# A change to a kernel

A Trainium2 kernel in Tile for eight cores. Each change is traced through the code before it is run; then its result is given, and at the end why.

## The inputs

From the reference program:

~~~python
kernel_name = 'mk_early_fusion_d1_tok_img1024_r4_6d58b0'
~~~

The reference program's inputs, by name, type and shape, before any split over the cores:

~~~text
x: bfloat16 [64, 3, 96, 96]
txt: bfloat16 [64, 32, 256]
L0_tok_W: bfloat16 [256, 768]
L0_tok_b: bfloat16 [256]
L0_tok_cls_token: bfloat16 [1, 1, 256]
L0_tok_pos_embedding: bfloat16 [1, 37, 256]
L0_attn_Wqkv: bfloat16 [256, 768]
L0_attn_bqkv: bfloat16 [768]
L0_attn_Wout: bfloat16 [256, 256]
L0_attn_bout: bfloat16 [256]
L0_ffn_wg: bfloat16 [256, 8]
L0_ffn_w1: bfloat16 [8, 256, 1024]
L0_ffn_b1: bfloat16 [8, 1024]
L0_ffn_w2: bfloat16 [8, 1024, 256]
L0_ffn_b2: bfloat16 [8, 256]
~~~

## The kernel

This version passes the check below. Parts that the changes do not touch are left out, as marked.

~~~python
from itertools import islice
import concourse.bass as bass
import concourse.tile as tile
from concourse import mybir
from concourse.libnrt import TRN2_NUM_CORES_PER_NODE, PhysicalAddress, get_dma_mask_from_physical, logical_to_physical_core_id
from concourse.masks import make_identity
from concourse.kernels.custom_comms.mesh import tile_mesh_allgather_device
F32 = mybir.dt.float32
BF = mybir.dt.bfloat16
U32 = mybir.dt.uint32
ALU = mybir.AluOpType
ACTF = mybir.ActivationFunctionType
AX = mybir.AxisListType
NT = 552
NTP = 640
E = 8
C = 192
CA = 128
CB = C - CA
CAP = 1104.0
GROUPS = [list(range(8))]
NP = [128, 128, 108, 108, 80]
OFF = [0, 128, 256, 364, 472]
def input_shard_spec():
    s = (("core_a", "core_b", "hbm"), None, None)
    return {"x": s + (None,), "txt": s}
def kernel(tc, ins, outs):
# ... lines 28 to 33 left out
    with tc.sbuf_pool(name="const", bufs=1) as cp, tc.sbuf_pool(name="sb", bufs=1) as sb, \
            tc.tile_pool(name="dr", bufs=1, space=bass.MemoryType.DRAM) as dr, \
# ... lines 36 to 38 left out
        ET = mybir.EngineType
        ms = tc.manual_schedule(engines={ET.PE, ET.Activation, ET.DVE, ET.Pool})
        ms.__enter__()
        xs = [ea.tile([96, 768], BF, name=f"xs{c}") for c in range(3)]
        for c, eng in enumerate((nc.sync, nc.scalar, nc.sync)):
            eng.dma_start(out=xs[c][:], in_=x[:, c].rearrange("b (r s) w -> b r (s w)", s=8))
        Wn = ea.tile([128, 2, 768], BF, name="Wn")
        for c, eng in enumerate((nc.scalar, nc.sync)):
            eng.dma_start(out=Wn[:, c], in_=ins["L0_tok_W"][c * 128:c * 128 + 128, :])
        wg = sb.tile([128, 2, 8], BF, name="wg")
        V = ea.tile([40, 256], BF, name="V")
        nc.scalar.dma_start(out=V[0:37], in_=ins["L0_tok_pos_embedding"][0])
        T = ea.tile([128, 2, 256], BF, name="T")
# ... lines 52 to 55 left out
        Wqkv = ea.tile([128, 2, 768], BF, name="Wqkv")
# ... lines 57 to 59 left out
        bkv = ea.tile([1, 512], BF, name="bkv")
        nc.sync.dma_start(out=bkv[:], in_=bqkv[:, 256:768])
        Vb = ea.tile([33, 256], BF, name="Vb")
        nc.sync.dma_start(out=Vb[32:33], in_=bqkv[:, 0:256])
        nc.sync.dma_start(out=Vb[0:32], in_=ins["L0_ffn_b1"].rearrange("e (j d) -> (e j) d", j=4))
        boutB = ea.tile([128, 256], BF, name="boutB")
        nc.sync.dma_start(out=boutB[:], in_=ins["L0_attn_bout"][:].partition_broadcast(128))
        Wout = ea.tile([128, 2, 256], BF, name="Wout")
        nc.sync.dma_start(out=Wout[:], in_=ins["L0_attn_Wout"].rearrange("(c p) e -> p c e", p=128))
        b2 = sb.tile([128, E, 256], BF, name="b2")
        b2s = sb.tile([128, E // 2, 256], BF, name="b2s")
        w1 = [sb.tile([128, 2, 1024], BF, name=f"w1_{e}") for e in range(E)]
        w2 = [sb.tile([128, 8, 256], BF, name=f"w2_{e}") for e in range(E)]
# ... lines 73 to 81 left out
        def iota(ap, pattern, base, mult=0):
            gp.iota(ap, pattern=pattern, base=base, channel_multiplier=mult, allow_small_or_imprecise_dtypes=True)
        ones = cp.tile([128, 512], BF, name="ones")
        nc.vector.memset(ones[:], 1.0)
        S = ea.tile([39, 3, 128], BF, name="S")
        nc.vector.memset(S[:], 0.0)
        eps = cp.tile([128, 1], F32, name="eps")
        nc.vector.memset(eps[:], 1e-5)
        avgb = cp.tile([128, 128], BF, name="avgb")
        nc.vector.memset(avgb[:], 1.0 / 256)
        onesf = cp.tile([1, 128], F32, name="onesf")
        nc.vector.memset(onesf[:], 1.0)
        ident = cp.tile([128, 128], BF, name="ident")
        make_identity(nc, ident[:])
        origc = cp.tile([128, 5], F32, name="origc")
        pv = cp.tile([128, 4], F32, name="pv")
# ... lines 98 to 113 left out
        iota69 = cp.tile([128, 8], F32, name="iota69")
        iota(iota69[:], [[69, 8]], 0)
        def pick(ap, pattern, base):
            gp.affine_select(out=ap, in_=ap, pattern=pattern, compare_op=ALU.not_equal, fill=1.0, base=base,
                             channel_multiplier=1)
# ... lines 119 to 124 left out
        sel = cp.tile([128, 5, 8], F32, name="sel")
        sel2 = cp.tile([128, 5, 8], F32, name="sel2")
        def image_select():
            nc.vector.tensor_tensor(out=sel[:], in0=origc[:].unsqueeze(2).to_broadcast([128, 5, 8]),
                                    in1=iota69[:].unsqueeze(1).to_broadcast([128, 5, 8]), op=ALU.subtract)
            nc.vector.tensor_scalar(out=sel2[:], in0=sel[:], scalar1=69.0, scalar2=None, op0=ALU.is_lt)
            nc.vector.scalar_tensor_tensor(out=sel[:], in0=sel[:], scalar=0.0, in1=sel2[:], op0=ALU.is_ge, op1=ALU.mult)
        origr = cp.tile([128, 5, 128], F32, name="origr")
        L = cp.tile([128, 5, NTP], BF, name="L")
        U = cp.tile([128, 128], BF, name="U")
        iotaC = cp.tile([128, C], BF, name="iotaC")
        iota8 = cp.tile([128, 8], F32, name="iota8")
        iotap = cp.tile([128, 2], F32, name="iotap")
        rmask = cp.tile([128, 8, 8], F32, name="rmask")
        def routing_consts():
            gp.affine_select(out=U[:], in_=ones[:, 0:128], pattern=[[1, 128]], compare_op=ALU.is_gt, fill=0.0,
                             base=0, channel_multiplier=-1)
            iota(iotaC[:], [[1, C]], 0)
            iota(iota8[:], [[1, 8]], 0)
            for p0, p1, col, base in ((0, 128, 0, 0), (0, 64, 1, CA), (64, 128, 1, CA)):
                iota(iotap[p0:p1, col:col + 1], [[0, 1]], base, 1)
            gp.memset(rmask[:], 1.0)
            gp.affine_select(out=rmask[:], in_=rmask[:], pattern=[[1, 8], [-1, 8]], compare_op=ALU.is_gt,
                             fill=0.0, base=0, channel_multiplier=0)
        def origins():
            gp.memset(origr[:], 2000.0)
            iota(origr[:, 0:2, :].rearrange("p t (b n) -> p (t b) n", b=4), [[69, 8], [1, 32]], 37)
            for j, nb in enumerate((3, 3, 2)):
                iota(origr[:, 2 + j, 0:36 * nb].rearrange("p (b n) -> p b n", b=nb), [[69, nb], [1, 36]], 1 + 207 * j)
            iota(origr[:, 4, 72:80], [[69, 8]], 0)
        def build_L(tiles):
            for i in tiles:
                gp.tensor_scalar(out=L[:, i], in0=origr[:].rearrange("p j q -> p (j q)"), scalar1=origc[:, i:i + 1],
                                 scalar2=None, op0=ALU.is_gt)
        xq = ea.tile([96, 3, 6, 8, 16], BF, name="xq")
        xT = ea.tile([128, 3, 2, 344], BF, name="xT")
        gp.memset(xT[:, :, :, 288:344], 0.0)
        Wt = ea.tile([128, 6, 256], BF, name="Wt")
        VT = sb.tile([128, 2, 33], F32, name="VT")
        wgf = ea.tile([128, 2, 9], F32, name="wgf")
        nc.vector.memset(wgf[:, :, 8:9], 1.0 / 256)
        whl = ea.tile([128, 2, 18], BF, name="whl")
        Vt = ea.tile([128, 2, 40], BF, name="Vt")
        TT = ea.tile([128, 2, 2, 128], BF, name="TT")
        WoT = ea.tile([128, 2, 256], BF, name="WoT")
        Wg = ea.tile([128, 2, 9], BF, name="Wg")
        graw = ea.tile([128, 8, 18], F32, name="graw")
        gsum = ea.tile([128, 8, 9], F32, name="gsum")
        Wwhl = ea.tile([128, 6, 18], BF, name="Wwhl")
        Vwhl = ea.tile([39, 18], BF, name="Vwhl")
        Hs = ea.tile([128, 5, 9], F32, name="Hs")
        xnT = ea.tile([128, 2, NTP], BF, name="xnT")
        hres = ea.tile([128, 5, 256], F32, name="hres")
        kvw = ea.tile([128, 5, 256], BF, name="kvw")
        kn = sb.tile([128, 5], F32, name="kn")
        selrk = sb.tile([128, 5, 8], BF, name="selrk")
        qb = ea.tile([128, 2, NTP], BF, name="qb")
        sqq = ea.tile([128, 2, NTP], BF, name="sqq")
        qk = ea.tile([128, 2, NTP], BF, name="qk")
        nc.vector.memset(qk[:, :, 256:NTP], 0.0)
        h2 = sb.tile([128, 5, 256], F32, name="h2")
        tm = sb.tile([128, 5, 256], BF, name="tm")
        wk_cm = tc.sbuf_pool(name="wk", bufs=5)
        wk = wk_cm.__enter__()
        def rsqrt(out_, in_, bias=None):
            nc.scalar.activation(out=out_, in_=in_, func=ACTF.Ln, **({} if bias is None else {"bias": bias}))
            nc.scalar.activation(out=out_, in_=out_, func=ACTF.Exp, scale=-0.5)
        with tc.psum_pool(name="ps", bufs=8) as pp:
            def ps(shape, dt, nm):
                return pp.tile(shape, dt, name=nm, tag="ps")
            def warm(k):
                w = ps([128, 512], F32, "warm")
                for _ in range(k):
                    nc.tensor.matmul(w[:], lhsT=ones[:, 0:128], rhs=ones[:], start=True, stop=True)
            def x_transpose(c, eng):
                xps = ps([128, 6, 96], BF, "xps")
                for w in range(6):
                    nc.tensor.transpose(xps[:, w, :], xq[:, c, w].rearrange("r s q -> r (s q)"), ident[0:96, 0:96])
                eng(out=xT[:, c, :, 0:288].rearrange("p s (r w) -> p s r w", w=6), in_=xps[:].rearrange("p w (r s) -> p s r w", s=2))
            def w_transpose(c, h, eng):
                wps = ps([128, 3, 128], BF, "wps")
                for q in range(3):
                    nc.tensor.transpose(wps[:, q, :], Wn[:, c, (3 * h + q) * 128:(3 * h + q) * 128 + 128], ident[:])
                eng(out=Wt[:, 3 * h:3 * h + 3, c * 128:c * 128 + 128], in_=wps[:])
            hsrc = {0: T[:, 0, :], 1: T[:, 1, :]}
            st, mv, xn, kvp, qps = {}, {}, {}, {}, {}
            rsd = sb.tile([128, 5], F32, name="rsd")
            mvs = sb.tile([128, 5, 2], F32, name="mvs")
            nshift = sb.tile([128, 5], F32, name="nshift")
            def patches(j):
                hps = ps([128, 256], F32, "hps")
                nc.tensor.matmul(hps[:], lhsT=S[:, j, :], rhs=V[0:39], start=True, stop=False, skip_group_check=True)
                for q in range(6):
                    nc.tensor.matmul(hps[:], lhsT=xT[:, q // 2, q % 2, 108 * j:108 * j + 128], rhs=Wt[:, q, :],
                                     start=False, stop=(q == 5), skip_group_check=True)
                hsrc[2 + j] = hps[:]
            def ln_stats(i):
                st = wk.tile([128, 6], F32, name="st")
                nc.vector.bn_stats(out=st[:], in_=hsrc[i])
                mv[i] = mvs[:, i]
                nc.vector.bn_aggr(out=mv[i], in_=st[:])
            def ln_rs(i):
                rsqrt(rsd[:, i:i + 1], mv[i][:, 1:2], eps[:])
            def ln_xn(i):
                xn[i] = wk.tile([128, 256], BF, name="xn")
                nc.vector.tensor_scalar(out=xn[i][:], in0=hsrc[i], scalar1=mv[i][:, 0:1], scalar2=rsd[:, i:i + 1],
                                        op0=ALU.subtract, op1=ALU.mult)
            def ln_transpose(i, eng):
                tps = ps([128, 2, 128], BF, "tps")
                for c in range(2):
                    nc.tensor.transpose(tps[:, c, :], xn[i][:, c * 128:c * 128 + 128], ident[:])
                eng(out=xnT[:, :, i * 128:i * 128 + 128], in_=tps[:])
            def residual(i):
                nc.vector.tensor_tensor(out=hres[:, i], in0=hsrc[i], in1=boutB[:], op=ALU.add)
            def kv_pe(i):
                kvp[i] = ps([128, 512], F32, "kvp")
                nc.tensor.matmul(kvp[i][:], lhsT=ones[0:1, 0:128], rhs=bkv[:], start=True, stop=False)
                for c in range(2):
                    nc.tensor.matmul(kvp[i][:], lhsT=xnT[:, c, i * 128:i * 128 + 128], rhs=Wqkv[:, c, 256:768],
                                     start=False, stop=(c == 1))
            def kv_post(i):
                ks = wk.tile([128, 256], BF, name="ks")
                scopy(out=ks[:], in_=kvp[i][:, 0:256])
                junk = wk.tile([128, 256], BF, name="junk")
                nc.scalar.activation(out=junk[:], in_=ks[:], func=ACTF.Square, accum_out=kn[:, i:i + 1])
                nc.vector.tensor_tensor(out=kvw[:, i], in0=ks[:], in1=kvp[i][:, 256:512], op=ALU.mult)
            def rk(i0, i1, root=True):
                if root:
                    rsqrt(kn[:, i0:i1], kn[:, i0:i1])
                nc.vector.tensor_tensor(out=selrk[:, i0:i1], in0=sel[:, i0:i1],
                                        in1=kn[:, i0:i1].unsqueeze(2).to_broadcast([128, i1 - i0, 8]), op=ALU.mult)
            def q_pe(t0, t1):
                for m in range(2):
                    qps[m] = ps([128, t1 - t0], F32, "qps")
                    for c in range(2):
                        nc.tensor.matmul(qps[m][:], lhsT=Wqkv[:, c, m * 128:m * 128 + 128], rhs=xnT[:, c, t0:t1],
                                         start=(c == 0), stop=(c == 1))
            def q_post(t0, t1):
                nc.vector.tensor_scalar(out=qb[:, 0, t0:t1], in0=qps[0][:], scalar1=VT[:, 0, 32:33], scalar2=None, op0=ALU.add)
                nc.scalar.activation(out=qb[:, 1, t0:t1], in_=qps[1][:], func=ACTF.Identity, bias=VT[:, 1, 32:33])
                for m in range(2):
                    if t0:
                        nc.scalar.activation(out=sqq[:, 1 - m, t0:t1], in_=qb[:, 1 - m, t0:t1], func=ACTF.Square)
                    else:
                        nc.vector.tensor_tensor(out=sqq[:, m, t0:t1], in0=qb[:, m, t0:t1], in1=qb[:, m, t0:t1], op=ALU.mult)
            def halves(eng, out_, in_):
                eng.tensor_copy(out=out_[:, ..., 0:9], in_=in_)
                eng.tensor_tensor(out=out_[:, ..., 9:18], in0=in_, in1=out_[:, ..., 0:9], op=ALU.subtract)
            def gate_centre():
                gps = ps([128, 8], F32, "gps")
                for c in range(2):
                    nc.tensor.matmul(gps[:], lhsT=avgb[:], rhs=wg[:, c], start=(c == 0), stop=(c == 1))
                nc.vector.tensor_tensor(out=wgf[:, :, 0:8], in0=wg[:], in1=gps[:].unsqueeze(1).to_broadcast([128, 2, 8]), op=ALU.subtract)
                halves(nc.vector, whl, wgf[:])
            def gate_transposes():
                vtp = ps([128, 2, 40], BF, "vtp")
                ttp = ps([128, 2, 2, 128], BF, "ttp")
                for c in range(2):
                    nc.tensor.transpose(vtp[:, c], V[:, c * 128:c * 128 + 128], ident[0:40, 0:40])
                for c in range(2):
                    for t in range(2):
                        nc.tensor.transpose(ttp[:, c, t], T[:, t, c * 128:c * 128 + 128], ident[:])
                yield
                scopy(out=Vt[:], in_=vtp[:])
                scopy(out=TT[:], in_=ttp[:])
                yield
            def gate_weights():
                gw = ps([128, 8, 18], F32, "gw")
                def g(out_, lhs, c, first=False):
                    nc.tensor.matmul(out_, lhsT=lhs, rhs=whl[:, c], start=first, stop=(c == 1), skip_group_check=True)
                for q in range(6):
                    for c in range(2):
# ... lines 297 to 299 left out
                for c in range(2):
                    g(gw[0:39, 7], Vt[:, c, 0:39], c)
                yield
                parts = ((slice(0, 128), slice(0, 7)), (slice(0, 39), slice(7, 8)))
                for p, k in parts:
                    vcopy(out=graw[p, k], in_=gw[p, k])
                yield
                for p, k in parts:
                    gp.tensor_tensor(out=gsum[p, k], in0=graw[p, k, 0:9], in1=graw[p, k, 9:18], op=ALU.add)
                halves(gp, Wwhl, gsum[:, 0:6])
                halves(gp, Vwhl, gsum[0:39, 7])
                yield
            def wout_transposes():
                wotp = ps([128, 2, 256], BF, "wotp")
                for c in range(2):
                    for m in range(2):
                        nc.tensor.transpose(wotp[:, c, m * 128:m * 128 + 128], Wout[:, m, c * 128:c * 128 + 128], ident[:])
                yield
                vcopy(out=WoT[:], in_=wotp[:])
                yield
            def wout_gate():
                w2p = ps([128, 2, 9], F32, "w2p")
                for m in range(2):
                    for c in range(2):
                        for h in range(2):
                            nc.tensor.matmul(w2p[:, m], lhsT=WoT[:, c, m * 128:m * 128 + 128], rhs=whl[:, c, 9 * h:9 * h + 9],
                                             start=(m == 0 and c == 0 and h == 0), stop=(c == 1 and h == 1), skip_group_check=True)
                vcopy(out=Wg[:], in_=w2p[:])
# ... lines 328 to 382 left out
            gws = gate_weights()
            next(gws)
            ln_xn(3)
            ln_stats(4)
            ln_rs(4)
            residual(2)
            kv_pe(1)
            ln_transpose(3, scopy)
            ln_xn(4)
            next(gws)
            next(gws)
            routing_consts()
            kv_post(0)
            residual(3)
            kv_pe(2)
            ln_transpose(4, scopy)
            wots = wout_transposes()
            next(wots)
            next(wots)
            residual(4)
            kv_post(1)
            vcopy(out=VT[:], in_=vps[:, :, 0:33])
            nc.vector.tensor_scalar(out=nshift[:], in0=mvs[:, :, 0], scalar1=-1.0, scalar2=None, op0=ALU.mult)
            rk(0, 2)
            q_pe(0, 256)
            kv_post(2)
            kv_pe(3)
            wout_gate()
            kv_pe(4)
            kv_post(3)
            q_post(0, 256)
            q_pe(256, 640)
            kv_post(4)
            rsqrt(kn[:, 2:5], kn[:, 2:5])
            Hps = gate_residual()
            q_post(256, 640)
            rk(2, 5, False)
            warm(1)
            kvT = ps([128, 2, 8], F32, "kvT")
            for c in range(2):
                for i in range(5):
                    nc.tensor.matmul(kvT[:, c, :], lhsT=kvw[0:NP[i], i, c * 128:c * 128 + 128], rhs=selrk[0:NP[i], i],
                                     start=(i == 0 and c == 0), stop=(i == 4), skip_group_check=True)
            kvs = sb.tile([128, 2, 8], BF, name="kvs")
            vcopy(out=kvs[:], in_=kvT[:])
            def times_kv(eng, c, t0, b0, nb, n):
                f = lambda a: a[:, c, t0:t0 + nb * n].rearrange("p (b n) -> p b n", b=nb)
                eng.tensor_tensor(out=f(qk), in0=f(qb), in1=kvs[:, c, b0:b0 + nb].unsqueeze(2).to_broadcast([128, nb, n]), op=ALU.mult)
            for t0, b0, nb, n in ((0, 0, 8, 32), (256, 0, 3, 36), (384, 3, 3, 36), (512, 6, 2, 36), (584, 0, 8, 1)):
                for c in range(2):
                    times_kv(gp if t0 and c else nc.vector, c, t0, b0, nb, n)
            nc.vector.tensor_tensor(out=Hs[:], in0=Hps[:, :, 0:9], in1=gsum[:, 6:7].to_broadcast([128, 5, 9]), op=ALU.add)
            warm(2)
            qnp = ps([128, 5], F32, "qnp")
            for j in range(5):
                for c in range(2):
                    nc.tensor.matmul(qnp[:, j:j + 1], lhsT=sqq[:, c, j * 128:j * 128 + 128], rhs=ones[:, 0:1],
                                     start=(j == 0 and c == 0), stop=(c == 1), skip_group_check=True)
            rq = sb.tile([128, 5], F32, name="rq")
            rsqrt(rq[:], qnp[:])
            ops_ = {}
            lgp = ps([128, 5, 9], F32, "lgp")
            for i in range(5):
                ops_[i] = ps([128, 256], F32, "ops_")
                for c in range(2):
                    nc.tensor.matmul(ops_[i][:], lhsT=qk[:, c, i * 128:i * 128 + 128], rhs=Wout[:, c, :], start=(c == 0), stop=(c == 1))
                for c in range(2):
                    nc.tensor.matmul(lgp[:, i], lhsT=qk[:, c, i * 128:i * 128 + 128], rhs=Wg[:, c], start=(i == 0 and c == 0),
                                     stop=(c == 1), skip_group_check=True)
            warm(8)
            var = sb.tile([128, 5], F32, name="var")
            rs2 = sb.tile([128, 5], F32, name="rs2")
            def second(i):
                nc.vector.scalar_tensor_tensor(out=h2[:, i], in0=ops_[i][:], scalar=rq[:, i:i + 1], in1=hres[:, i], op0=ALU.mult, op1=ALU.add)
                junk = wk.tile([128, 256], BF, name="junk")
                nc.scalar.activation(out=junk[:], in_=h2[:, i], func=ACTF.Square, bias=nshift[:, i:i + 1], accum_out=var[:, i:i + 1])
            lg9 = sb.tile([128, 5, 9], F32, name="lg9")
            second(0)
            nc.vector.tensor_tensor(out=Hs[:], in0=Hps[:, :, 9:18], in1=Hs[:], op=ALU.add)
            second(1)
            second(2)
            nc.vector.tensor_tensor(out=lg9[:], in0=lgp[:], in1=rq[:].unsqueeze(2).to_broadcast([128, 5, 9]), op=ALU.mult)
            second(3)
            nc.vector.tensor_tensor(out=lg9[:], in0=lg9[:], in1=Hs[:], op=ALU.add)
            second(4)
            mx = sb.tile([128, 5, 8], F32, name="mx")
            ix = sb.tile([128, 5, 8], U32, name="ix")
            for i in range(5):
                nc.vector.max(out=mx[:, i, :], in_=lg9[:, i, 0:8])
            dm = sb.tile([128, 5], F32, name="dm")
            nc.vector.tensor_tensor(out=dm[:], in0=lg9[:, :, 8], in1=nshift[:], op=ALU.add)
            for i in range(5):
                nc.vector.max_index(out=ix[:, i, :], in_max=mx[:, i, :], in_values=lg9[:, i, 0:8])
            nc.vector.tensor_tensor(out=dm[:], in0=dm[:], in1=dm[:], op=ALU.mult)
            nmean = sb.tile([128, 5], F32, name="nmean")
            nc.vector.tensor_scalar(out=nmean[:], in0=lg9[:, :, 8], scalar1=-1.0, scalar2=None, op0=ALU.mult)
            M = sb.tile([128, 5, 2, 8], BF, name="M")
            nc.vector.tensor_tensor(out=M[:], in0=iota8[:].unsqueeze(1).unsqueeze(1).to_broadcast([128, 5, 2, 8]),
                                    in1=ix[:, :, 0:2].unsqueeze(3).to_broadcast([128, 5, 2, 8]), op=ALU.is_equal)
            nc.vector.scalar_tensor_tensor(out=var[:], in0=var[:], scalar=1.0 / 256, in1=dm[:], op0=ALU.mult, op1=ALU.subtract)
            rsqrt(rs2[:], var[:], eps[:])
            Ms = sb.tile([128, 5, 8], BF, name="Ms")
            nc.vector.tensor_tensor(out=Ms[:], in0=M[:, :, 0], in1=M[:, :, 1], op=ALU.add)
            rps = ps([128, 5, 8], F32, "rps")
            for i in range(5):
                nc.tensor.matmul(rps[:, i, :], lhsT=U[:], rhs=Ms[:, i], start=(i == 0), stop=(i == 0), skip_group_check=True)
            for i in range(4):
                for j in range(i + 1, 5):
                    nc.tensor.matmul(rps[:, j, :], lhsT=ones[0:NP[i], 0:128], rhs=Ms[0:NP[i], i], start=False, stop=(i == j - 1), skip_group_check=True)
            Mf = M[:].rearrange("p i k e -> p i (k e)")
            cps = ps([128, 16], F32, "cps")
            for i in range(5):
                nc.tensor.matmul(cps[:], lhsT=ones[0:NP[i], 0:128], rhs=Mf[0:NP[i], i], start=(i == 0), stop=(i == 4))
            warm(4)
            big = sb.tile([128, 5, 8], F32, name="big")
            nc.vector.tensor_scalar(out=big[:], in0=Ms[:], scalar1=-1000.0, scalar2=1000.0, op0=ALU.mult, op1=ALU.add)
            nm = sb.tile([128, 5], F32, name="nm")
            nc.vector.tensor_tensor(out=nm[:], in0=nmean[:], in1=rs2[:], op=ALU.mult)
            def normed(eng, i):
                eng.tensor_scalar(out=tm[:, i], in0=h2[:, i], scalar1=nmean[:, i:i + 1], scalar2=rs2[:, i:i + 1], op0=ALU.add, op1=ALU.mult)
            build_L((4,))
            normed(gp, 2)
            normed(gp, 1)
            normed(nc.vector, 0)
            for i in range(3, 5):
                nc.scalar.activation(out=tm[:, i], in_=h2[:, i], func=ACTF.Identity, scale=rs2[:, i:i + 1], bias=nm[:, i:i + 1])
            dl = sb.tile([128, 5, 8], F32, name="dl")
            nc.vector.tensor_tensor(out=dl[:], in0=mx[:], in1=mx[:, :, 0:1].to_broadcast([128, 5, 8]), op=ALU.subtract)
            sp = sb.tile([128, 5, 8], F32, name="sp")
            nc.vector.tensor_tensor(out=sp[:], in0=rps[:], in1=big[:], op=ALU.add)
            nc.vector.tensor_tensor(out=dl[:], in0=dl[:], in1=rs2[:].unsqueeze(2).to_broadcast([128, 5, 8]), op=ALU.mult)
            mine = sb.tile([1, 16], F32, name="mine")
            nc.scalar.copy(out=mine[:], in_=cps[0:1])
            every = sb.tile([1, 8, 16], F32, name="every")
            tile_mesh_allgather_device(tc, every[:], mine[:], "R p f -> S p R f", replica_groups=GROUPS)
            sp_b = sb.tile([128, 5, 8], BF, name="sp_b")
            nc.scalar.copy(out=sp_b[:], in_=sp[:])
            ex = sb.tile([128, 5, 8], F32, name="ex")
            nc.scalar.activation(out=ex[:], in_=dl[:], func=ACTF.Exp)
            first_gelu = sb.tile([1, 1], F32, name="first_gelu")
            nc.scalar.activation(out=first_gelu[:], in_=ex[0:1, 0, 0:1], func=ACTF.Gelu)
            Pe = {}
            def build_P(e):
                Pe[e] = pPool.tile([128, 5, C], BF, name="P")
                for i in range(5):
                    nc.vector.tensor_scalar(out=Pe[e][:, i, :], in0=iotaC[:], scalar1=sp[:, i, e:e + 1], scalar2=None, op0=ALU.is_equal)
            build_P(0)
        wk_cm.__exit__(None, None, None)
        ea_cm.__exit__(None, None, None)
        with tc.psum_pool(name="ps2", bufs=1) as pp, tc.psum_pool(name="ps3", bufs=2) as pq, \
                tc.sbuf_pool(name="ff", bufs=2) as ff, tc.sbuf_pool(name="hP", bufs=4) as hP, \
                tc.sbuf_pool(name="tP", bufs=1) as tP, \
                tc.sbuf_pool(name="fin", bufs=1) as fin:
            def misc(shape):
                return pp.tile(shape, F32, name="misc", tag="misc")
            accs = [pp.tile([128, 2, 256], F32, name=f"acc{b}") for b in range(3)]
            def acc(j, n=128):
                return accs[j % 3][0:n, j // 3, :]
            rows = [128, 128, 128, 128, 40]
            spans = [((0, 4), (37, 69), 0, 0), ((4, 8), (37, 69), 1, 0), ((0, 3), (1, 37), 2, 0), ((3, 6), (1, 37), 3, 0),
                     ((6, 8), (1, 37), 4, 0), ((0, 8), (0, 1), 4, 72)]
            hg = fin.tile([128, 5, 256], F32, name="hg")
            def residual_in_order():
                hd = dr.tile([NT, 256], F32, name="hd")
                hv = hd[:].rearrange("(b t) d -> b t d", b=8)
                for (b0, b1), (t0, t1), i, p in spans:
                    nc.sync.dma_start(out=hv[b0:b1, t0:t1], in_=h2[p:p + (b1 - b0) * (t1 - t0), i])
                nc.sync.dma_start(out=hg[:, 0:4], in_=hd[0:512].rearrange("(i p) d -> p i d", p=128))
                nc.sync.dma_start(out=hg[0:40, 4], in_=hd[512:NT])
            def in_order(out_, lo, hi):
                ov = out_[:, 0:NT].rearrange("p (b t) -> p b t", b=8)
                for eng, o, i, b in ((vcopy, ov[:, :, 37:69], lo[:, 0:256], 8), (vcopy, ov[:, 0:3, 1:37], lo[:, 256:364], 3),
                                     (scopy, ov[:, 3:8, 1:37], hi[:, 0:180], 5), (scopy, ov[:, :, 0:1], hi[:, 180:188], 8)):
                    eng(out=o, in_=i.rearrange("p (b t) -> p b t", b=b))
            rank = sb.tile([128, 5, 2, 8], F32, name="rank")
            build_P(1)
            xg, hTs, yA, yC, PA, PC = {}, {}, {}, {}, {}, {}
            def mm(*a, **k):
                return lambda: nc.tensor.matmul(*a, **k)
            def gather(e):
                xps = pp.tile([128, 2, C], F32, name="xps")
                xg[e] = ff.tile([128, 2, C], BF, name="xg")
                for c in range(2):
                    for i in range(5):
                        yield mm(xps[:, c, :], lhsT=tm[0:NP[i], i, c * 128:c * 128 + 128], rhs=Pe[e][0:NP[i], i, :],
                                 start=(i == 0), stop=(i == 4))
                yield lambda: nc.vector.tensor_copy(out=xg[e][:], in_=xps[:])
            def layer1(e, hc):
                if hc == 0:
                    hTs[e] = hP.tile([128, 8, C], BF, name="hT")
                hps = pq.tile([128, C], F32, name="hps")
                for c in range(2):
                    nc.tensor.matmul(hps[:], lhsT=w1[e][:, c, hc * 128:hc * 128 + 128], rhs=xg[e][:, c, :],
                                     start=(c == 0), stop=(c == 1))
                r = e * 4 + hc // 2
                nc.scalar.activation(out=hTs[e][:, hc, :], in_=hps[:], func=ACTF.Gelu, bias=VT[:, hc % 2, r:r + 1])
            def layer2_own(e):
                yps = pp.tile([128, 256], F32, name="yps", tag="yps")
                for hc in range(8):
                    yield mm(yps[:], lhsT=hTs[e][:, hc, 0:CA], rhs=w2[e][:, hc, :], start=(hc == 0), stop=(hc == 7))
                yA[e] = sb.tile([128, 256], BF, name=f"yA{e}")
                yield lambda: nc.vector.tensor_tensor(out=yA[e][:], in0=yps[:], in1=b2[:, e], op=ALU.add)
            def layer2_shared(p):
                yps = misc([128, 2, 128])
                def f():
                    for d in range(2):
                        for c in range(2):
                            for hc in range(8):
                                nc.tensor.matmul(yps[:, c, 64 * d:64 * d + 64], lhsT=w2[2 * p + d][:, hc, c * 128:c * 128 + 128],
                                                 rhs=hTs[2 * p + d][:, hc, CA:C], start=(d == 0 and c == 0 and hc == 0),
                                                 stop=(hc == 7), skip_group_check=True)
                yield f
                yT = ff.tile([128, 2, 128], BF, name="yT")
                yield lambda: scopy(out=yT[:], in_=yps[:])
                tps = pp.tile([128, 256], BF, name="misc", tag="misc")
                def turn():
                    for c in range(2):
                        nc.tensor.transpose(tps[:, c * 128:c * 128 + 128], yT[:, c], ident[:])
                yield turn
                yC[p] = sb.tile([128, 256], BF, name=f"yC{p}")
                yield lambda: nc.vector.tensor_tensor(out=yC[p][:], in0=tps[:], in1=b2s[:, p], op=ALU.add)
            def select(PT, p0, p1, col, e):
                nc.vector.scalar_tensor_tensor(out=PT[p0:p1, 0:NT], in0=spB[p0:p1, e, 0:NT], scalar=iotap[p0:p1, col:col + 1],
                                               in1=gB[p0:p1, e, 0:NT], op0=ALU.is_equal, op1=ALU.mult)
            def combine(PT, y, tiles=range(5), first=False):
                for i in tiles:
                    yield mm(acc(i), lhsT=PT[:, 128 * i:128 * i + 128], rhs=y[:], start=first and i < 2, stop=False, skip_group_check=True)
            PTs = {k: tP.tile([128, NTP], BF, name=f"PT{i}") for i, k in enumerate([*range(8), *(("s", p) for p in range(4))])}
            for t in PTs.values():
                nc.gpsimd.memset(t[:, NT:NTP], 0.0)
            def select_own(e):
                yield lambda: select(PTs[e], 0, 128, 0, e)
            def pool_select_own(e):
                gp.tensor_scalar(out=PTs[e][:, 0:NT], in0=spB[:, e, 0:NT], scalar1=iotap[:, 0:1], scalar2=None, op0=ALU.is_equal)
                gp.tensor_tensor(out=PTs[e][:, 0:NT], in0=PTs[e][:, 0:NT], in1=gB[:, e, 0:NT], op=ALU.mult)
            def select_shared(p):
                yield lambda: select(PTs["s", p], 0, 64, 1, 2 * p)
                yield lambda: select(PTs["s", p], 64, 128, 1, 2 * p + 1)
            def combine_own(e):
                yield from combine(PTs[e], yA[e])
            def combine_shared(p):
                yield from combine(PTs["s", p], yC[p])
            def run(*gens):
                for g in gens:
                    for f in g:
                        f()
            def row_bcast(src, nm, res):
                sbf = src
                rowT = sb.tile([8, NTP], BF, name=nm + "T")
                nc.gpsimd.memset(rowT[:, NT:NTP], 0.0)
                tps = [misc([8, 364]), pp.tile([8, 188], F32, name="yps", tag="yps")]
                def f():
                    for i in range(5):
                        h, a = i // 3, OFF[i] - OFF[i // 3 * 3]
                        nc.tensor.matmul(tps[h][:, a:a + NP[i]], lhsT=sbf[0:NP[i], i], rhs=ident[0:NP[i], 0:NP[i]],
                                         start=(i % 3 == 0), stop=True, skip_group_check=True)
                    in_order(rowT, tps[0], tps[1])
                yield f
                dd = dr.tile([8, NT], BF, name=nm + "D")
                nc.sync.dma_start(out=dd[:], in_=rowT[:, 0:NT])
                bb = sb.tile([128, E, NT], BF, name=nm + "B")
                for e0, e1 in ((0, 2), (2, 8)):
                    nc.sync.dma_start(out=bb[:, e0:e1].rearrange("p e t -> p (e t)"),
                                      in_=dd[e0:e1].rearrange("e t -> (e t)").partition_broadcast(128))
                res.append((rowT, bb))
            spr, gr = [], []
            run(gather(0))
            rows_sp = row_bcast(sp_b, "sp", spr)
            next(rows_sp)()
            kps = accs[2][:, 1, 0:80].rearrange("p (j f) -> p j f", j=5)
            def residuals():
                for j in range(5):
                    for i in range(5):
                        yield mm(kps[:, j, :], lhsT=L[0:NP[i], i, j * 128:j * 128 + 128], rhs=Mf[0:NP[i], i],
                                 start=(i == 0 and j == 0), stop=(i == 4), skip_group_check=True)
            def step(e, n, *gens):
                rest = (f for g in gens for f in g)
                for hc in range(8):
                    layer1(e, hc)
                    for _ in range(n * hc // 8, n * (hc + 1) // 8):
                        f = next(rest, None)
                        if f is not None:
                            f()
                for f in rest:
                    f()
            def result(j, out_):
                nc.vector.tensor_tensor(out=out_, in0=acc(j, rows[j]), in1=hg[0:rows[j], j], op=ALU.add)
            def extra_unit(e, base):
                so, P, Pg, xo, hT, y, PT = extra
                nc.vector.tensor_scalar(out=so[:, 0:5], in0=sp[:, :, e], scalar1=float(base), scalar2=None, op0=ALU.subtract)
                vcopy(out=so[:, 5:10], in_=g[:, :, e])
                for i in range(5):
                    nc.vector.tensor_scalar(out=P[:, i, 0:128], in0=iotaC[:, 0:128], scalar1=so[:, i:i + 1], scalar2=None, op0=ALU.is_equal)
                    nc.vector.tensor_scalar(out=Pg[:, i, 0:128], in0=iotaC[:, 0:128], scalar1=so[:, i:i + 1],
                                            scalar2=so[:, 5 + i:6 + i], op0=ALU.is_equal, op1=ALU.mult)
                xps = pp.tile([128, 2, C], F32, name="xps")
                for c in range(2):
                    for i in range(5):
                        nc.tensor.matmul(xps[:, c, 0:128], lhsT=tm[0:NP[i], i, c * 128:c * 128 + 128],
                                         rhs=P[0:NP[i], i, 0:128], start=(i == 0), stop=(i == 4))
                nc.vector.tensor_copy(out=xo[:, :, 0:128], in_=xps[:, :, 0:128])
                for hc in range(8):
                    hps = pq.tile([128, C], F32, name="hps")
                    for c in range(2):
                        nc.tensor.matmul(hps[:, 0:128], lhsT=w1[e][:, c, hc * 128:hc * 128 + 128], rhs=xo[:, c, 0:128],
                                         start=(c == 0), stop=(c == 1))
                    r = e * 4 + hc // 2
                    nc.scalar.activation(out=hT[:, hc, 0:128], in_=hps[:, 0:128], func=ACTF.Gelu, bias=VT[:, hc % 2, r:r + 1])
                yps = pp.tile([128, 256], F32, name="yps", tag="yps")
                for hc in range(8):
                    nc.tensor.matmul(yps[:], lhsT=hT[:, hc, 0:128], rhs=w2[e][:, hc, :], start=(hc == 0), stop=(hc == 7))
                nc.vector.tensor_tensor(out=y[:], in0=yps[:], in1=b2[:, e], op=ALU.add)
                pps = [misc([128, 364]), pp.tile([128, 188], F32, name="yps", tag="yps")]
                for i in range(5):
                    a = OFF[i] - OFF[i // 3 * 3]
                    nc.tensor.matmul(pps[i // 3][:, a:a + NP[i]], lhsT=Pg[0:NP[i], i, 0:128], rhs=ident[0:NP[i], 0:NP[i]],
                                     start=(i % 3 == 0), stop=True, skip_group_check=True)
                in_order(PT, pps[0], pps[1])
                run(combine(PT, y))
            def delayed(fn):
                yield fn
            ev = sb.tile([128, 8, 16], F32, name="ev")
            def capacity():
                evp = misc([128, 128])
                nc.tensor.matmul(evp[:], lhsT=onesf[:], rhs=every[:].rearrange("p r f -> p (r f)"), start=True, stop=True)
                scopy(out=ev[:].rearrange("p r f -> p (r f)"), in_=evp[:])
                evm = sb.tile([128, 8, 24], F32, name="evm")
                gp.tensor_tensor(out=evm[:, :, 0:16], in0=ev[:], in1=mymask[:].unsqueeze(2).to_broadcast([128, 8, 16]), op=ALU.mult)
                gp.tensor_copy(out=evm[:, :, 16:24], in_=ev[:, :, 0:8])
                for h in (4, 2, 1):
                    gp.tensor_tensor(out=evm[:, 0:h], in0=evm[:, 0:h], in1=evm[:, h:2 * h], op=ALU.add)
                gp.tensor_tensor(out=evm[:, 0, 8:16], in0=evm[:, 0, 8:16], in1=evm[:, 0, 16:24], op=ALU.add)
                gk = sb.tile([128, 5, 2, 8], F32, name="gk")
                gp.tensor_tensor(out=gk[:], in0=rank[:], op=ALU.add,
                                 in1=evm[:, 0, 0:16].rearrange("p (k e) -> p k e", k=2).unsqueeze(1).to_broadcast([128, 5, 2, 8]))
                gp.tensor_scalar(out=gk[:], in0=gk[:], scalar1=CAP, scalar2=None, op0=ALU.is_lt)
                gp.tensor_tensor(out=gk[:], in0=gk[:], in1=Mg[:], op=ALU.mult)
                g = sb.tile([128, 5, 8], BF, name="g")
                gp.tensor_tensor(out=g[:], in0=gk[:, :, 0], in1=gk[:, :, 1], op=ALU.add)
                return g
            def largest_count():
                cnt = sb.tile([1, 8, 8], F32, name="cnt")
                nc.vector.tensor_tensor(out=cnt[:], in0=ev[0:1, :, 0:8], in1=ev[0:1, :, 8:16], op=ALU.add)
                nc.vector.tensor_reduce(out=cnt[:, 0, 0:1], in_=cnt[:].rearrange("p r e -> p (r e)"), axis=AX.X, op=ALU.max)
                nc.vector.tensor_copy(out=cnti[:], in_=cnt[:, 0, 0:1])
            def cap_gen():
                gl.append(capacity())
                yield lambda: None
            allo = [fin.tile([rows[j], 8, 256], BF, name=f"allo{j}") for j in range(5)]
            cnti = sb.tile([1, 1], mybir.dt.int32, name="cnti")
            gl = []
            step(0, 37, gather(1), delayed(lambda: build_P(2)), rows_sp, residuals())
            spB = spr[0][1]
            mymask = cp.tile([128, 8], F32, name="mymask")
            nc.vector.tensor_copy(out=mymask[:], in_=rmask[:].rearrange("p q r -> p (q r)")[:, bass.ds(pid * 8, 8)])
            vcopy(out=rank[:].rearrange("p i k e -> p i (k e)"), in_=kps)
            build_P(3)
            z = sb.tile([128, 5], F32, name="z")
            nc.vector.tensor_reduce(out=z[:], in_=ex[:], axis=AX.X, op=ALU.add)
            s2 = sb.tile([128, 5], F32, name="s2")
            nc.vector.tensor_reduce(out=s2[:], in_=ex[:, :, 0:2], axis=AX.X, op=ALU.add)
            nc.vector.scalar_tensor_tensor(out=s2[:], in0=z[:], scalar=1e-9, in1=s2[:], op0=ALU.mult, op1=ALU.max)
            nc.vector.reciprocal(out=s2[:], in_=s2[:])
            gv = sb.tile([128, 5, 2], F32, name="gv")
            nc.vector.tensor_tensor(out=gv[:], in0=ex[:, :, 0:2], in1=s2[:].unsqueeze(2).to_broadcast([128, 5, 2]), op=ALU.mult)
            Mg = sb.tile([128, 5, 2, 8], F32, name="Mg")
            gp.tensor_tensor(out=Mg[:], in0=M[:], in1=gv[:].unsqueeze(3).to_broadcast([128, 5, 2, 8]), op=ALU.mult)
            step(1, 20, gather(2), layer2_own(0))
            build_P(4)
            ga = gather(3)
            sh = layer2_shared(0)
            step(2, 25, islice(ga, 3), cap_gen(), ga, islice(sh, 2), layer2_own(1), sh)
            g = gl[0]
            for j in range(5):
                gp.memset(allo[j][:, 1:8], 0.0)
            ga = gather(4)
            build_P(5)
            step(3, 21, islice(ga, 6), row_bcast(g, "g", gr), ga, layer2_own(2))
            gB = gr[0][1]
            for e in (3, 5, 6, 7):
                pool_select_own(e)
            residual_in_order()
            largest_count()
            build_P(6)
            sh1 = layer2_shared(1)
            step(4, 28, gather(5), islice(sh1, 2), select_own(0), layer2_own(3), sh1, select_own(1), select_shared(0))
            build_P(7)
            most = nc.values_load(cnti[0:1, 0:1], min_val=0, max_val=2 * NT)
            def part(p, tiles):
                yield from combine(PTs[p], yC[p[1]] if isinstance(p, tuple) else yA[p], tiles, p == 0)
            first, others = (0,), (1, 2, 3, 4)
            step(5, 25, gather(6), part(0, first), select_own(2), layer2_own(4), part(1, first), select_shared(1))
            step(6, 26, gather(7), part(("s", 0), first), select_own(4), layer2_own(5),
                 part(2, first), select_shared(2), part(3, first))
            sh2 = layer2_shared(2)
            step(7, 18, part(("s", 1), first), islice(sh2, 2), select_shared(3), layer2_own(6), sh2,
                 part(4, first), part(5, first))
            sh3 = layer2_shared(3)
            run(islice(sh3, 2), part(("s", 2), first), layer2_own(7), part(6, first), sh3)
            late = (0, 1, ("s", 0), 2, 3, ("s", 1), 4, 5, ("s", 2), 6)
            for j in range(5):
                for p in (late if j else ()) + (7, ("s", 3)):
                    run(part(p, (j,)))
                result(j, allo[j][:, 0])
            ms.__exit__(None, None, None)
            with tc.collective(replica_groups=GROUPS, shared_outs=[a[:, 1:8] for a in allo], sems=5) as cc:
                for arm in tc.SwitchCoreId([mybir.EngineType.Pool], n=TRN2_NUM_CORES_PER_NODE):
                    r = arm.logical % 8
                    dst = logical_to_physical_core_id(arm.logical - r)
                    if r:
                        pa = PhysicalAddress.from_phys(dst)
                        for j in range(5):
                            cc.remote_dma(allo[j][:, r], allo[j][:, 0], remote_sem=cc.sems[j], pid=pa.pnc, routing_id=pa.rid,
                                          dma_engine_mask=get_dma_mask_from_physical(arm.pa.phys, dst))
                    else:
                        cc.wait_entry_barrier(synchronizes=[a[:, 1:8] for a in allo])
                        inc = sum(bin(get_dma_mask_from_physical(logical_to_physical_core_id(arm.logical + s), dst)).count("1")
                                  for s in range(1, 8))
                        for j in range(5):
                            cc.wait_inc(cc.sems[j], inc, acquire=[allo[j][:, 1:8]])
            of = out.rearrange("(r b) t d -> (b t) r d", r=8)
            def store(j):
                nc.sync.dma_start(out=of[128 * j:128 * j + rows[j]], in_=allo[j][:])
            with tc.If(rank_id < 1, preferred_fallthrough_block=True):
                for j in range(5):
                    store(j)
            extra = [fin.tile([128] + sh, dt, name=f"extra{i}") for i, (sh, dt) in enumerate(
                (([10], F32), ([5, 128], BF), ([5, 128], BF), ([2, 128], BF), ([8, 128], BF), ([256], BF), ([NTP], BF)))]
            nc.gpsimd.memset(extra[-1][:, NT:NTP], 0.0)
            with tc.If(most > C, preferred_fallthrough_block=False):
                for e in range(E):
                    extra_unit(e, C)
                with tc.If(most > C + 128):
                    for e in range(E):
                        extra_unit(e, C + 128)
                        extra_unit(e, C + 256)
                for j in range(5):
                    again = fin.tile([rows[j], 256], BF, name=f"again{j}")
                    result(j, again[:])
                    tile_mesh_allgather_device(tc, allo[j][:], again[:], "R p f -> S p R f", replica_groups=GROUPS, stream="again")
                    store(j)
~~~

## The check

Each version is built for the chip and then run in the instruction-level simulator with its race detector on. The run must end, and the outputs must be finite and agree with the reference within bounds. A version can fail by a data race, a semaphore race, a deadlock, NaN or inf, wrong values, a read of memory that it has not written, or a refusal by the build. The simulator fills memory that was never written with NaN and refuses most reads of bytes that still belong to an earlier tile. Tile gives a tile its slot at its first write; tiles of one tag take their slots in the order in which the code first writes them, while other ready work may be reordered; a deadlock over slots is found when the kernel is built.

## Change 1, to the kernel above

~~~diff
--- before.py
+++ after.py
@@ -584,14 +584,15 @@
                 yield lambda: nc.vector.tensor_tensor(out=yA[e][:], in0=yps[:], in1=b2[:, e], op=ALU.add)
             def layer2_shared(p):
                 yps = misc([128, 2, 128])
-                def f():
-                    for d in range(2):
+                def f(ds):
+                    for d in ds:
                         for c in range(2):
                             for hc in range(8):
                                 nc.tensor.matmul(yps[:, c, 64 * d:64 * d + 64], lhsT=w2[2 * p + d][:, hc, c * 128:c * 128 + 128],
                                                  rhs=hTs[2 * p + d][:, hc, CA:C], start=(d == 0 and c == 0 and hc == 0),
                                                  stop=(hc == 7), skip_group_check=True)
-                yield f
+                yield lambda: f((0,))
+                yield lambda: f((1,))
                 yT = ff.tile([128, 2, 128], BF, name="yT")
                 yield lambda: scopy(out=yT[:], in_=yps[:])
                 tps = pp.tile([128, 256], BF, name="misc", tag="misc")
@@ -751,7 +752,7 @@
             build_P(4)
             ga = gather(3)
             sh = layer2_shared(0)
-            step(2, 25, islice(ga, 3), cap_gen(), ga, islice(sh, 2), layer2_own(1), sh)
+            step(2, 26, islice(ga, 3), cap_gen(), ga, islice(sh, 3), layer2_own(1), sh)
             g = gl[0]
             for j in range(5):
                 gp.memset(allo[j][:, 1:8], 0.0)
@@ -765,24 +766,25 @@
             largest_count()
             build_P(6)
             sh1 = layer2_shared(1)
-            step(4, 28, gather(5), islice(sh1, 2), select_own(0), layer2_own(3), sh1, select_own(1), select_shared(0))
+            step(4, 29, gather(5), islice(sh1, 3), select_own(0), layer2_own(3), sh1, select_own(1), select_shared(0))
             build_P(7)
             most = nc.values_load(cnti[0:1, 0:1], min_val=0, max_val=2 * NT)
             def part(p, tiles):
                 yield from combine(PTs[p], yC[p[1]] if isinstance(p, tuple) else yA[p], tiles, p == 0)
             first, others = (0,), (1, 2, 3, 4)
             step(5, 25, gather(6), part(0, first), select_own(2), layer2_own(4), part(1, first), select_shared(1))
-            step(6, 26, gather(7), part(("s", 0), first), select_own(4), layer2_own(5),
-                 part(2, first), select_shared(2), part(3, first))
+            step(6, 26, gather(7), part(("s", 0), first), select_own(4), part(2, first), select_shared(2), part(3, first), layer2_own(5))
             sh2 = layer2_shared(2)
-            step(7, 18, part(("s", 1), first), islice(sh2, 2), select_shared(3), layer2_own(6), sh2,
+            step(7, 19, part(("s", 1), first), islice(sh2, 3), select_shared(3), layer2_own(6), sh2,
                  part(4, first), part(5, first))
             sh3 = layer2_shared(3)
-            run(islice(sh3, 2), part(("s", 2), first), layer2_own(7), part(6, first), sh3)
             late = (0, 1, ("s", 0), 2, 3, ("s", 1), 4, 5, ("s", 2), 6)
+            parts = [(f for p in late + (7, ("s", 3)) for f in part(p, (j,))) for j in range(5)]
+            run(islice(sh3, 1), layer2_own(7), islice(sh3, 2), part(("s", 2), first), part(6, first), islice(parts[1], 2),
+                part(7, first), islice(sh3, 1), islice(parts[1], 1), sh3, islice(parts[1], 4), part(("s", 3), first))
             for j in range(5):
-                for p in (late if j else ()) + (7, ("s", 3)):
-                    run(part(p, (j,)))
+                if j:
+                    run(parts[j])
                 result(j, allo[j][:, 0])
             ms.__exit__(None, None, None)
             with tc.collective(replica_groups=GROUPS, shared_outs=[a[:, 1:8] for a in allo], sems=5) as cc:
~~~

### Trace

1. The hunks, in order.
- `layer2_shared`: `f` becomes `f(ds)` and is yielded twice, `f((0,))` then `f((1,))`. It touches the `misc` tag's tile `yps` (one bank), `w2` and `hTs`. The generator now has 5 items.
- Step 2: `islice(sh, 3)`, n = 26.
- Step 4: `islice(sh1, 3)`, n = 29.
- Step 6: `layer2_own(5)` moves behind the parts and selects. Step 7: `islice(sh2, 3)`, n = 19.
- Tail: a new list `parts` of five generators, a new interleaved `run(...)`, and a result loop `if j: run(parts[j])`. It touches `accs[0..2]`, `PTs`, `yA`, `yC`, and the tags `yps` and `misc`.

2. Split of `f`. Do the two halves keep the accumulation group? Trip d=0, c=0, hc=0 has `start` true; every later matmul, d=1 included, has it false. The d=1 columns 64:128 and 192:256 lie in the same bank, where the start cleared the bits, so their first writes overwrite. Between the halves another start could harm only if it hit this bank. In the tail `layer2_own(7)` comes between, and it uses the `yps` tag's bank. Since `misc` has one slot, still held until `scopy` reads it, nobody else can enter that bank. Closed by `tag="misc"` against `tag="yps"`.

3. Counts. `gather` gives 10 matmuls and a copy, 11. `layer2_own` gives 9.
- Step 2: 11+1+5+9 = 26.
- Step 4: 11+5+1+9+1+2 = 29.
- Step 6: 11+1+1+1+2+1+9 = 26.
- Step 7: 1+5+2+9+1+1 = 19.
All agree with n.

4. `islice(sh, 3)` runs f0, f1 and the `scopy`. The turn, which allocates `tps` in `misc`, comes with the later `sh`. Does `tps` wait for a release that comes after it in program order? Its slot needs the `scopy` of `yps`, which is issued earlier. No cycle.

5. Step 6 order. `part(2, first)` reads `yA[2]` (step 3) and `PTs[2]` (`select_own(2)`, step 5). `part(3, first)` reads `yA[3]` (step 4) and `PTs[3]` from `pool_select_own(3)`. None needs `yA[5]`, which `part(5, first)` reads only in step 7, after `layer2_own(5)`. Closed by the order of the steps.

6. `hT` has bufs=4, so `hTs[7]` takes the slot of `hTs[3]`. Its readers, `layer2_own(3)` and `sh1`, were issued in step 4. `sh3` reads `hTs[6]` and `hTs[7]` after step 7. No slot is still needed.

7. Tail run, items of `sh3`: `islice(sh3, 1)` is f0, `layer2_own(7)` 9 items, `islice(sh3, 2)` is f1 and `scopy`, `islice(sh3, 1)` the turn, and `sh3` the add that writes `yC[3]`. `part(("s", 3), first)` follows it. For tile 0 all twelve sources are met: 0, 1, s0, 2, 3, s1, 4 and 5 in the steps, then s2, 6, 7 and s3 here. `result(0, ...)` is complete.

8. Now the list: `parts = [(f for p in late + (7, ("s", 3)) for f in part(p, (j,))) for j in range(5)]`. Which j does a generator see when it is drawn? Python evaluates only the outermost iterable, `late + (7, ("s", 3))`, when the generator is made. `part(p, (j,))` runs on the draw, and `j` there is the variable of the list comprehension, shared by all five generators. The comprehension ends with j = 4 before any is drawn. The later `for j in range(5)` of `kernel` binds a different variable and does not alter it. So `parts[1]`, `parts[2]`, `parts[3]` and `parts[4]` all yield matmuls with `tiles = (4,)`.

9. Follow the first trips. `islice(parts[1], 2)` gives `combine(PTs[0], yA[0], (4,), True)` and then source 1 on tile 4. In `combine`, `start=first and i < 2` with i = 4 is false. `acc(4)` is `accs[1][:, 1, :]`. In the passing code the start for this bank came from i = 1, p = 0, on `acc(1) = accs[1][:, 0, :]`. No printed line now issues that matmul, so nothing clears bank `accs[1]`. The Trainium skill (the PSUM page) says that a matmul without `first_mm` adds wherever the bit is set, and that bits and data persist until TensorE clears them. All eight banks belonged to the earlier pool `ps` (bufs=8), so this matmul meets an earlier tile's bytes and bits.

10. The result loop. At j = 1 `run(parts[1])` finishes the remaining sources, again on tile 4. Then `result(1, allo[1][:, 0])` reads `acc(1, 128)`, the 256 fp32 columns 0:256 of `accs[1]`. Which matmul wrote them under that name? Tiles 1, 2 and 3 are named by no drawn part; only `extra_unit`, later and conditional, names them. So the columns are unwritten in this tile. The same holds for `acc(2) = accs[2][:, 0]`, whose bank only had `kps` written in columns 256:336, and for `acc(3) = accs[0][:, 1]`. At j = 2, 3 and 4 tile 4 gets all twelve sources again, four times in total.

11. Could the tile writes of `accs[1]` make the build content? The tile has a first write, that of `acc(4)`, so it gets a slot; the printed lines show no dependency that cannot be met. Partitions and legality are unchanged: `PT[:, 512:640]` by `y`, 256 columns in one bank. Nothing there stops it earlier.

12. Weighing. The split and the reorderings close. The late binding of `j` is certain on every schedule. Its first effect is that bank `accs[1]` is accumulated into without a start, and then columns of `acc(1)` that no instruction wrote are read by VectorE; those bytes still hold an earlier `ps` tile. The check should refuse such a read. NaN or wrong sums in rows 128 to 551 would be the result only where the read were let through. The forecast is a read of unwritten or stale PSUM.

Verdict before the run: it reads memory that it has not written, or goes out of bounds (chance of passing: 2 in 100).

### Result

The version read memory that it had not written, or went out of bounds.

~~~text
concourse.bass_interp.WorkerFailure: Worker process crashed during simulation: 1 (exit code 1), 2 (exit code 1), 3 (exit code 1), 4 (exit code 1), 5 (exit code 1), 6 (exit code 1), 7 (exit code 1), 8 (exit code 1)
Worker 1 raised RuntimeError: Attempt to read data for psum tensor acc1_826 (id: 51) accessed memory that's potentially conflicting with
- warm_762 (line 194, id: 49)
(The other workers' errors are in this exception's `raised`, and on stderr.)
~~~

## Trying a fix

Steps 8 to 10 found this fault. The message's `acc1_826` (id 51) is `accs[1]`, where `warm_762` (id 49, line 194) had its bytes. A repair must give each generator its own `j`.

~~~diff
--- before.py
+++ after.py
@@ -780,5 +780,8 @@
             sh3 = layer2_shared(3)
             late = (0, 1, ("s", 0), 2, 3, ("s", 1), 4, 5, ("s", 2), 6)
-            parts = [(f for p in late + (7, ("s", 3)) for f in part(p, (j,))) for j in range(5)]
+            def tile_parts(j):
+                for p in late + (7, ("s", 3)):
+                    yield from part(p, (j,))
+            parts = [tile_parts(j) for j in range(5)]
             run(islice(sh3, 1), layer2_own(7), islice(sh3, 2), part(("s", 2), first), part(6, first), islice(parts[1], 2),
                 part(7, first), islice(sh3, 1), islice(parts[1], 1), sh3, islice(parts[1], 4), part(("s", 3), first))
~~~

`j` is now a parameter, so each generator keeps its own tile. `parts[1]` begins with source 0 on `acc(1)`, whose start clears bank `accs[1]` before tile 4 uses it. Its seven early draws (0, 1, s0, 2, 3, s1, 4) read finished `yA` and `yC`; five remain, twelve in all. The early start leaves `acc(0)` alone in `accs[0]`. The remaining risk is a slot or ordering fault in the new tail that the first fault hid, which looks small. Chance of passing: 93 in 100.

The patched version passed the check.

The pass confirms that the shared `j` was the fault and that the split and the new tail order hold without it; the patched version was not run on a chip. The patch cures the fault and gives up nothing: the early draws of tile 1 stay. No other place needs mending. The forecast's "start clears bank `accs[1]`" holds for its bits only, not its data. That `result(1, ...)` made the refused read stays unproven.

## Why change 1 failed

By Python's rule a generator expression evaluates only its outermost iterable when it is made; the rest runs on the draw and sees the variable of the enclosing comprehension. Before the change `run(part(p, (j,)))` drew each generator inside its own trip, while `j` was current. A chip would be harmed too (not run): the PSUM page says such a matmul adds to stale data where the bit is set, and tiles 1 to 3 would never be combined.

The trace in hindsight. Step 9 is false where it says that bits and data persist until TensorE clears them: a start clears only the bits, and the data stay until some write replaces them, which may be one by VectorE or ScalarE. The verdict does not need that clause. Step 8 decided it; steps 9 and 10 carried it to the missing start and the unwritten columns. The counts 26, 29, 26 and 19 hold on recount, as do the twelve sources of tile 0 and the four repeats of tile 4.

The result settles step 11's doubt: the build did not stop the kernel first. It confirms step 9's earlier tile. It leaves open which read was refused, step 9's accumulating matmul or the VectorE read that step 12 expected. The patched version passed with the split and the reorderings in place, which bears out steps 2 to 7. No deciding step rested on left-out lines.

To carry over. When instructions are deferred through generator expressions or closures built in a loop or comprehension, check which loop value each one sees when it is drawn or called. Where they are PSUM matmuls, check too that the matmul carrying `start` for each accumulation bank is still issued, ahead of those that rely on it.
